# A change to a kernel

A Trainium2 kernel in Tile for eight cores. Each change is traced through the code before it is run; then its result is given, and at the end why.

## The inputs

From the reference program:

~~~python
kernel_name = 'mk_adaln_d1_jaxref_r4_4d9074'
~~~

The reference program's inputs, by name, type and shape, before any split over the cores:

~~~text
L0_attn_x: bfloat16 [4, 1024, 256]
L0_attn_Wq: bfloat16 [256, 256]
L0_attn_Wv: bfloat16 [256, 256]
L0_attn_Wo: bfloat16 [256, 256]
L0_attn_Wg: bfloat16 [256, 256]
L0_attn_beta: bfloat16 [16]
L0_attn_ln_gamma: bfloat16 [256]
L0_attn_ln_beta: bfloat16 [256]
L0_ffn_Wg: bfloat16 [256, 8]
L0_ffn_bg: bfloat16 [8]
L0_ffn_W1: bfloat16 [8, 256, 1024]
L0_ffn_b1: bfloat16 [8, 1024]
L0_ffn_W2: bfloat16 [8, 1024, 256]
L0_ffn_b2: bfloat16 [8, 256]
L0_c: bfloat16 [4, 256]
L0_wmod: bfloat16 [256, 1536]
~~~

## The kernel

This version passes the check below. Parts that the changes do not touch are left out, as marked.

~~~python
import numpy as np
import concourse.bass as bass
from concourse import mybir
from concourse.kernels.custom_comms.operand import get_peer_info
from concourse.libnrt import PhysicalAddress, logical_to_physical_core_id
BF = mybir.dt.bfloat16
F32 = mybir.dt.float32
I32 = mybir.dt.int32
U32 = mybir.dt.uint32
I16 = mybir.dt.int16
ALU = mybir.AluOpType
ACT = mybir.ActivationFunctionType
AX = mybir.AxisListType
D = 256
NT = 4
E = 8
FF = 1024
N0 = 160
NR = N0 - 128
BS = 64
NOV = 3
NBX = 12
W = E * N0
BIG = 512.0
CAP = 1229.0
GROUPS = [list(range(8))]
PIECES = ((0,), (1,), (2,), (3,))
def _rank_pa(arm, r):
    phys = logical_to_physical_core_id(arm.logical - arm.logical % 8 + r, arm.node_id_4)
    return PhysicalAddress.from_phys(phys, node_id=arm.node_id_4)
def input_shard_spec():
    return {
        "L0_attn_x": (("core_a", "core_b"), None, None),
        "L0_c": (("core_a", "core_b"), None),
    }
# ... lines 36 to 38 left out
    ident = np.eye(128)
    ut = (p[:, None] < p[None, :]).astype(np.float64)
    ones = np.ones((128, 128))
    cd = np.eye(128) - 1.0 / 256
    co = np.full((128, 128), -1.0 / 256)
# ... lines 44 to 59 left out
def kernel(tc, ins, outs):
    nc = tc.nc
    V, S, G, T = nc.vector, nc.scalar, nc.gpsimd, nc.tensor
# ... lines 63 to 69 left out
    with ExitStack() as st:
        cp = st.enter_context(tc.tile_pool(name="const", bufs=1))
        wp = st.enter_context(tc.tile_pool(name="work", bufs=3))
        sta = ExitStack()
        ap = sta.enter_context(tc.tile_pool(name="att", bufs=1))
        ps = sta.enter_context(tc.tile_pool(name="ps", bufs=6, space=bass.MemoryType.PSUM))
        psm = sta.enter_context(tc.tile_pool(name="psm", bufs=1, space=bass.MemoryType.PSUM))
        cnt_i = [0]
        cur = [cp]
        def sb(shape, dt=F32, name=None, pool=None):
            pool = pool or cur[0]
            cnt_i[0] += 1
            return pool.tile(shape, dt, name=(name or "t") + str(cnt_i[0]))
        def pst(shape, dt=F32):
            cnt_i[0] += 1
            return ps.tile(shape, dt, tag="g", name="g" + str(cnt_i[0]))
        warm = sb([128, 1], F32, "warm")
        V.memset(warm[:], 0.0)
        S.activation(out=warm[:], in_=warm[:], func=ACT.Gelu_apprx_tanh)
        x_prev = sb([128, NT, D], BF, "xp")
        nc.scalar.dma_start(out=x_prev[:], in_=x_in[0, 0:512, :].rearrange("(i p) d -> p i d", p=128))
        bet16 = sb([16, 1], BF, "b16")
        nc.scalar.dma_start(out=bet16[:], in_=ins["L0_attn_beta"].rearrange("(p o) -> p o", o=1))
        ccol = sb([128, 2], BF, "cc")
        nc.scalar.dma_start(out=ccol[:], in_=ins["L0_c"][0, :].rearrange("(k p) -> p k", p=128))
        x_own = sb([128, NT, D], BF, "xo")
        nc.sync.dma_start(out=x_own[:], in_=x_in[0, bass.ds(half * 512, 512), :].rearrange("(i p) d -> p i d", p=128))
        base = sb([128, 768], BF, "base")
        nc.sync.dma_start(out=base[:], in_=base_d[:, :])
        ident, ut, ones = base[:, 0:128], base[:, 128:256], base[:, 256:384]
        cd, co = base[:, 384:512], base[:, 512:640]
        ranku = base[:, 640:768]
        cur[0] = ap
        wmod = sb([128, 2, 1536], BF, "wmod")
        wmv = ins["L0_wmod"].rearrange("(k p) d -> p k d", p=128)
        nc.sync.dma_start(out=wmod[:, :, 0:768], in_=wmv[:, :, 0:768])
        wnat = {}
        for nm in ("Wv", "Wg", "Wq"):
            wnat[nm] = sb([128, 2, D], BF, nm)
            nc.sync.dma_start(out=wnat[nm][:], in_=ins["L0_attn_" + nm].rearrange("(k p) d -> p k d", p=128))
        nc.sync.dma_start(out=wmod[:, :, 768:1536], in_=wmv[:, :, 768:1536])
        wnat["Wo"] = sb([128, 2, D], BF, "Wo")
        nc.sync.dma_start(out=wnat["Wo"][:], in_=ins["L0_attn_Wo"].rearrange("(k p) d -> p k d", p=128))
        cur[0] = cp
        onesf = sb([128, 512], F32, "onesf")
        G.memset(onesf[:], 1.0)
# ... lines 116 to 119 left out
        G.iota(hsi[:], [[1, 16], [0, 16]], base=0, channel_multiplier=-1)
        G.tensor_scalar(out=hs[:], in0=hsi[:], scalar1=0.0, scalar2=None, op0=ALU.is_equal)
        sel16 = hs[:].rearrange("h a b -> h (a b)")
        gbcol = sb([128, 2, 2], BF, "gb")
        nc.sync.dma_start(out=gbcol[:, 0, :], in_=ins["L0_attn_ln_gamma"].rearrange("(k p) -> p k", p=128))
        nc.sync.dma_start(out=gbcol[:, 1, :], in_=ins["L0_attn_ln_beta"].rearrange("(k p) -> p k", p=128))
        core = sb([128, 192], F32, "core")
        nc.sync.dma_start(out=core[:], in_=core_d[bass.ds(pid, 1), :, :].rearrange("o p f -> (o p) f"))
# ... lines 128 to 144 left out
        onecol = sb([128, 1], BF, "onec")
        G.memset(onecol[:], 1.0 / 256)
        def rstd_of(var_ap, n, eng=G, floor=False):
            ve = sb([128, n], F32, "ve")
            if floor:
                eng.tensor_scalar(out=ve[:], in0=var_ap, scalar1=0.0, scalar2=1e-5, op0=ALU.max, op1=ALU.add)
            else:
                eng.tensor_scalar(out=ve[:], in0=var_ap, scalar1=1e-5, scalar2=None, op0=ALU.add)
            r = sb([128, n], F32, "rs")
            G.tensor_tensor(out=r[:], in0=ve[:], in1=mhalf[:, 0:n], op=ALU.pow)
            return r
        def stats(xs):
            stt = sb([128, NT, 6], F32, "st")
            mv = sb([128, NT, 2], F32, "mv")
            for i in range(NT):
                V.bn_stats(out=stt[:, i, :], in_=xs[:, i, :])
                V.bn_aggr(out=mv[:, i, :], in_=stt[:, i, :])
            return mv
        def normalize(xs, mean, r):
            nmr = sb([128, NT], F32, "nmr")
            V.scalar_tensor_tensor(out=nmr[:], in0=mean, scalar=-1.0, in1=r[:], op0=ALU.mult, op1=ALU.mult)
            xn_ = sb([128, NT, D], BF, "xn")
            for i in (0, 2, 1, 3):
                if i < 2:
                    V.tensor_scalar(out=xn_[:, i, :], in0=xs[:, i, :], scalar1=r[:, i : i + 1], scalar2=nmr[:, i : i + 1], op0=ALU.mult, op1=ALU.add)
                else:
                    S.activation(out=xn_[:, i, :], in_=xs[:, i, :], func=ACT.Identity, scale=r[:, i : i + 1], bias=nmr[:, i : i + 1])
            return xn_
        def transpose_rows(xn_, scale, bias):
            hT_ = sb([128, 2, 512], BF, "hT")
            for k in range(2):
                tp_ = pst([128, 512], BF)
                for i in range(NT):
                    T.transpose(tp_[:, i * 128 : (i + 1) * 128], xn_[:, i, k * 128 : (k + 1) * 128], ident)
                if k == 0:
                    S.activation(out=hT_[:, k, :], in_=tp_[:], func=ACT.Identity, scale=scale[:, k : k + 1], bias=bias[:, k : k + 1])
                else:
                    V.tensor_scalar(out=hT_[:, k, :], in0=tp_[:], scalar1=scale[:, k : k + 1], scalar2=bias[:, k : k + 1], op0=ALU.mult, op1=ALU.add)
            return hT_
        def tanh(out, in_, scale):
            S.activation(out=out, in_=in_, func=ACT.Tanh, scale=scale)
        cur[0] = ap
        lam16 = sb([16, 1], F32, "l16")
        tanh(lam16[:], bet16[:], 0.5)
        tcol = sb([128, 2], F32, "tc")
        tanh(tcol[:], ccol[:], 0.5)
        mv = stats(x_own)
        r1 = rstd_of(mv[:, :, 1], NT, V)
        V.tensor_scalar(out=lam16[:], in0=lam16[:], scalar1=0.5, scalar2=0.5, op0=ALU.mult, op1=ALU.add)
        s2 = sb([128, 2], F32, "s2")
        V.scalar_tensor_tensor(out=s2[:], in0=tcol[:], scalar=1.0, in1=ccol[:], op0=ALU.add, op1=ALU.mult)
        sc = sb([128, 2], BF, "sc")
        S.activation(out=sc[:], in_=s2[:], func=ACT.Copy, scale=0.5)
        pwr = sb([16, 512], BF, "pwr")
        V.memset(pwr[:, 511:512], 1.0)
        V.tensor_tensor_scan(out=pwr[:, 0:511][:, ::-1], data0=lam16[:].to_broadcast([16, 511]), data1=onesf[0:16, 1:512], initial=1.0, op0=ALU.mult, op1=ALU.mult)
        wt_ps = pst([128, NT, 16], BF)
        for i in range(NT):
            T.transpose(wt_ps[:, i, :], pwr[:, i * 128 : (i + 1) * 128], ident[0:16, 0:16])
        mvp = stats(x_prev)
        rp = rstd_of(mvp[:, :, 1], NT, V)
        nmp = sb([128, NT], F32, "nmp")
        V.tensor_scalar(out=nmp[:], in0=mvp[:, :, 0], scalar1=-1.0, scalar2=None, op0=ALU.mult)
        wt = sb([128, 3, NT, 16], BF, "wt")
        S.copy(out=wt[:, 0], in_=wt_ps[:])
        xn = normalize(x_own, mv[:, :, 0], r1)
        mcol = sb([128, 12], F32, "mcol", cp)
        mc_ps = psm.tile([128, 12], F32, name="mc_ps", tag="sm")
        def modcols(blks):
            for blk in blks:
                for k in range(2):
                    T.matmul(mc_ps[:, blk : blk + 1], lhsT=wmod[:, k, blk * 128 : (blk + 1) * 128], rhs=sc[:, k : k + 1], start=(k == 0), stop=(k == 1))
            b0, b1_ = blks[0], blks[-1] + 1
            V.tensor_copy(out=mcol[:, b0:b1_], in_=mc_ps[:, b0:b1_])
        modcols(range(0, 6))
        V.tensor_scalar(out=mcol[:, 2:4], in0=mcol[:, 2:4], scalar1=1.0, scalar2=None, op0=ALU.add)
        sa, ca1 = mcol[:, 0:2], mcol[:, 2:4]
        sbt, cb1 = mcol[:, 6:8], mcol[:, 8:10]
        wT = {}
        def wtrans(nm):
            wT[nm] = sb([128, 2, D], BF, nm + "T")
            tp = pst([128, 2, D], BF)
            for k in range(2):
                for m in range(2):
                    T.transpose(tp[:, k, m * 128 : (m + 1) * 128], wnat[nm][:, m, k * 128 : (k + 1) * 128], ident)
            S.copy(out=wT[nm][:], in_=tp[:])
        for nm in ("Wv", "Wg", "Wq"):
            wtrans(nm)
        lamc = sb([128, 2], F32, "lamc", cp)
        lm_ps = psm.tile([128, 2], F32, name="lm_ps", tag="sm2")
        for j in range(2):
            T.matmul(lm_ps[:, j : j + 1], lhsT=sel16[:, j * 128 : (j + 1) * 128], rhs=lam16[:], start=True, stop=True)
        S.copy(out=lamc[:], in_=lm_ps[:])
        V.tensor_tensor(out=wt[:, 1], in0=wt_ps[:], in1=rp[:].unsqueeze(2).to_broadcast([128, NT, 16]), op=ALU.mult)
        V.tensor_tensor(out=wt[:, 2], in0=wt[:, 1], in1=nmp[:].unsqueeze(2).to_broadcast([128, NT, 16]), op=ALU.mult)
        hT = transpose_rows(xn, ca1, sa)
        def proj(nm, j):
            o = pst([128, 512])
            for k in range(2):
                T.matmul(o[:], lhsT=wT[nm][:, k, j * 128 : (j + 1) * 128], rhs=hT[:, k, :], start=(k == 0), stop=(k == 1))
            return o
        hp_ps = psm.tile([128, 48], F32, name="hp_ps", tag="sm2")
        for k in range(2):
            for i in range(NT):
                T.matmul(hp_ps[:, k * 16 : (k + 1) * 16], lhsT=x_prev[:, i, k * 128 : (k + 1) * 128], rhs=wt[:, 1, i, :], start=(i == 0), stop=False)
            for i in range(NT):
                T.matmul(hp_ps[:, k * 16 : (k + 1) * 16], lhsT=ones, rhs=wt[:, 2, i, :], start=False, stop=(i == NT - 1))
        for i in range(NT):
            T.matmul(hp_ps[:, 32:48], lhsT=ones, rhs=wt[:, 0, i, :], start=(i == 0), stop=(i == NT - 1))
        hp = sb([128, 2, 16], BF, "hp")
        saw = sb([128, 2, 16], F32, "saw")
        for k in range(2):
            S.activation(out=saw[:, k, :], in_=hp_ps[:, 32:48], func=ACT.Copy, scale=sa[:, k : k + 1])
            V.scalar_tensor_tensor(out=hp[:, k, :], in0=hp_ps[:, k * 16 : (k + 1) * 16], scalar=ca1[:, k : k + 1], in1=saw[:, k, :], op0=ALU.mult, op1=ALU.add)
        v_ps = [proj("Wv", 0), proj("Wv", 1)]
        cv_ps = psm.tile([128, 2, 16], F32, name="cv_ps", tag="sm2")
        for j in range(2):
            for k in range(2):
                T.matmul(cv_ps[:, j, :], lhsT=wT["Wv"][:, k, j * 128 : (j + 1) * 128], rhs=hp[:, k, :], start=(k == 0), stop=(k == 1))
        carry = sb([128, 2], F32, "carry")
        cvm = sb([128, 2, 16], F32, "cvm")
        for j in range(2):
            V.scalar_tensor_tensor(out=cvm[:, j, :], in0=cv_ps[:, j, :], scalar=1.0, in1=core[:, j * 16 : (j + 1) * 16], op0=ALU.mult, op1=ALU.mult, accum_out=carry[:, j : j + 1])
        state = sb([128, 2, 512], BF, "state")
        y = sb([128, 2, 512], BF, "y")
        gate = sb([128, 2, 512], BF, "gate")
        qs = sb([128, 2, 512], BF, "qs")
        th = sb([128, 2, 512], BF, "th")
        gsb = sb([128, 2, 512], BF, "gsb")
        for j in range(2):
            g_ps = proj("Wg", j)
            tanh(th[:, j, :], g_ps[:], 0.5)
            S.copy(out=gsb[:, j, :], in_=g_ps[:])
            G.tensor_tensor(out=th[:, j, :], in0=th[:, j, :], in1=gsb[:, j, :], op=ALU.mult)
            G.tensor_tensor(out=gate[:, j, :], in0=th[:, j, :], in1=gsb[:, j, :], op=ALU.add)
        for j in range(2):
            V.tensor_tensor_scan(out=state[:, j, :], data0=lamc[:, j : j + 1].to_broadcast([128, 512]), data1=v_ps[j][:], initial=carry[:, j : j + 1], op0=ALU.mult, op1=ALU.add)
            q_ps = proj("Wq", j)
            S.copy(out=qs[:, j, :], in_=q_ps[:])
            V.tensor_tensor(out=y[:, j, :], in0=state[:, j, :], in1=qs[:, j, :], op=ALU.mult)
        yc_ps = []
        z = sb([128, 2, 512], BF, "z")
        yc2 = sb([128, 2, 512], BF, "yc2")
        for j in range(2):
            yc = pst([128, 512])
            for k in range(2):
                T.matmul(yc[:], lhsT=(cd if k == j else co), rhs=y[:, k, :], start=(k == 0), stop=(k == 1))
            S.activation(out=yc2[:, j, :], in_=yc[:], func=ACT.Square)
            yc_ps.append(yc)
        for j in range(2):
            V.tensor_tensor(out=z[:, j, :], in0=gate[:, j, :], in1=yc_ps[j][:], op=ALU.mult)
        modcols(range(6, 10))
        V.tensor_scalar(out=mcol[:, 8:10], in0=mcol[:, 8:10], scalar1=1.0, scalar2=None, op0=ALU.add)
        gac = sb([128, 3, 2], F32, "gac")
        G.tensor_scalar(out=gac[:, 0, :], in0=mcol[:, 4:6], scalar1=0.0, scalar2=2.0, op0=ALU.is_ge, op1=ALU.mult)
        G.tensor_scalar(out=gac[:, 0, :], in0=gac[:, 0, :], scalar1=-1.0, scalar2=None, op0=ALU.add)
        G.tensor_tensor(out=gac[:, 1, :], in0=gac[:, 0, :], in1=mcol[:, 4:6], op=ALU.mult)
        G.tensor_scalar(out=gac[:, 1, :], in0=gac[:, 1, :], scalar1=0.25, scalar2=0.5, op0=ALU.max, op1=ALU.mult)
        G.tensor_tensor(out=gac[:, 2, :], in0=gac[:, 0, :], in1=gac[:, 1, :], op=ALU.mult)
        wos = sb([128, 2, D], BF, "wos")
        for m in range(2):
            G.tensor_scalar(out=wos[:, m, :], in0=wnat["Wo"][:, m, :], scalar1=gac[:, 2, m : m + 1], scalar2=None, op0=ALU.mult)
        wogb = sb([128, 2, 2, D], BF, "wogb")
        gbf = sb([128, 2, 2], F32, "gbf")
        G.tensor_copy(out=gbf[:], in_=gbcol[:])
        tp = pst([128, 2, D], BF)
        for k in range(2):
            for m in range(2):
                T.transpose(tp[:, k, m * 128 : (m + 1) * 128], wos[:, m, k * 128 : (k + 1) * 128], ident)
        for w in range(2):
            for k in range(2):
                S.activation(out=wogb[:, w, k, :], in_=tp[:, k, :], func=ACT.Copy, scale=gbf[:, w, k : k + 1])
        var_ps = psm.tile([128, NT], F32, name="var_ps", tag="sm")
        for i in range(NT):
            for k in range(2):
                T.matmul(var_ps[:, i : i + 1], lhsT=yc2[:, k, i * 128 : (i + 1) * 128], rhs=onecol[:], start=(k == 0), stop=(k == 1))
        r2 = rstd_of(var_ps[:], NT, V)
        x1 = sb([128, NT, D], F32, "x1", cp)
        xs = sb([128, 2, NT], F32, "xs")
        junk = sb([128, D], F32, "junk")
        for i in range(NT):
            cps = pst([128, D])
            T.matmul(cps[:], lhsT=ident, rhs=x_own[:, i, :], start=True, stop=False)
            for k in range(2):
                T.matmul(cps[:], lhsT=gate[:, k, i * 128 : (i + 1) * 128], rhs=wogb[:, 1, k, :], start=False, stop=(k == 1))
            csb = wp.tile([128, D], F32, name="csb", bufs=4)
            S.copy(out=csb[:], in_=cps[:])
            aps = pst([128, D])
            for k in range(2):
                T.matmul(aps[:], lhsT=z[:, k, i * 128 : (i + 1) * 128], rhs=wogb[:, 0, k, :], start=(k == 0), stop=(k == 1))
            V.scalar_tensor_tensor(out=x1[:, i, :], in0=aps[:], scalar=r2[:, i : i + 1], in1=csb[:], op0=ALU.mult, op1=ALU.add, accum_out=xs[:, 0, i : i + 1])
            S.activation(out=junk[:], in_=x1[:, i, :], func=ACT.Square, accum_out=xs[:, 1, i : i + 1])
        cur[0] = cp
        mean2 = sb([128, NT], F32, "mean2")
        V.tensor_scalar(out=mean2[:], in0=xs[:, 0, :], scalar1=1.0 / 256, scalar2=None, op0=ALU.mult)
        msq = sb([128, NT], F32, "msq")
        V.scalar_tensor_tensor(out=msq[:], in0=xs[:, 0, :], scalar=1.0 / 65536, in1=xs[:, 0, :], op0=ALU.mult, op1=ALU.mult)
        var2 = sb([128, NT], F32, "var2")
        V.scalar_tensor_tensor(out=var2[:], in0=xs[:, 1, :], scalar=1.0 / 256, in1=msq[:], op0=ALU.mult, op1=ALU.subtract)
        r3 = rstd_of(var2[:], NT, G, True)
        xn2 = normalize(x1, mean2[:], r3)
        h2T = transpose_rows(xn2, cb1, sbt)
        lg_ps = psm.tile([128, NT, E], F32, name="lg_ps", tag="sm")
        for i in range(NT):
            for k in range(2):
                T.matmul(lg_ps[:, i, :], lhsT=h2T[:, k, i * 128 : (i + 1) * 128], rhs=wr[:, k, :], start=(k == 0), stop=False)
            T.matmul(lg_ps[:, i, :], lhsT=ones, rhs=bg[:], start=False, stop=True)
        mx = sb([128, NT, 8], F32, "mx")
        mi = sb([128, NT, 8], U32, "mi")
# ... lines 354 to 357 left out
        oh = sb([128, NT, 2, E], BF, "oh")
        io8 = small[:, 0:8].unsqueeze(1).unsqueeze(1).to_broadcast([128, NT, 2, E])
        V.tensor_tensor(out=oh[:], in0=mi[:, :, 0:2].unsqueeze(3).to_broadcast([128, NT, 2, E]), in1=io8, op=ALU.is_equal)
        sel = sb([128, NT, E], BF, "sel")
        V.tensor_tensor(out=sel[:], in0=oh[:, :, 0, :], in1=oh[:, :, 1, :], op=ALU.add)
        re_ps = psm.tile([128, NT + 1, E], F32, name="re_ps", tag="sm2")
        for i in range(NT):
            for j in range(i + 1):
                T.matmul(re_ps[:, i, :], lhsT=(ranku if j == i else ones), rhs=sel[:, j, :], start=(j == 0), stop=(j == i))
        for j in range(NT):
            T.matmul(re_ps[:, NT, :], lhsT=ones, rhs=sel[:, j, :], start=(j == 0), stop=(j == NT - 1))
        rank = sb([128, NT + 1, E], F32, "rank")
        V.tensor_copy(out=rank[:], in_=re_ps[:])
        n8 = rank[:, NT, :]
        tot_ps = psm.tile([128, 16], F32, name="tot_ps", tag="sm")
        for i in range(NT):
            T.matmul(tot_ps[:], lhsT=ones, rhs=oh[:, i].rearrange("p k e -> p (k e)"), start=(i == 0), stop=(i == NT - 1))
        tot = sb([128, 16], F32, "tot")
        S.copy(out=tot[:], in_=tot_ps[:])
        scb = sb([128, 2, 128], BF, "scb")
        G.tensor_copy(out=scb[:], in_=sc[:].unsqueeze(2).to_broadcast([128, 2, 128]))
        mr_ps = pst([128, D])
        for k in range(2):
            T.matmul(mr_ps[:], lhsT=scb[:, k, :], rhs=wmod[:, k, 1280:1536], start=(k == 0), stop=(k == 1))
        gbx = sb([128, 3, D], F32, "gbx")
        S.copy(out=gbx[:, 0, :], in_=mr_ps[:])
        G.tensor_scalar(out=gbx[:, 1, :], in0=gbx[:, 0, :], scalar1=0.0, scalar2=2.0, op0=ALU.is_ge, op1=ALU.mult)
        G.tensor_scalar(out=gbx[:, 1, :], in0=gbx[:, 1, :], scalar1=-1.0, scalar2=None, op0=ALU.add)
        G.tensor_tensor(out=gbx[:, 2, :], in0=gbx[:, 1, :], in1=gbx[:, 0, :], op=ALU.mult)
        G.tensor_scalar(out=gbx[:, 2, :], in0=gbx[:, 2, :], scalar1=0.25, scalar2=None, op0=ALU.max)
        G.tensor_tensor(out=gbx[:, 0, :], in0=gbx[:, 2, :], in1=gbx[:, 1, :], op=ALU.mult)
        gbrow = gbx[:, 0, :]
        b1c = sb([128, E, 8], F32, "b1c")
        b1p = pst([128, 64], BF)
        T.transpose(b1p[:], b1n[:], ident[0:64, 0:64])
        S.copy(out=b1c[:].rearrange("p e f -> p (e f)"), in_=b1p[:])
        sta.close()
        pacc = st.enter_context(tc.tile_pool(name="pacc", bufs=1, space=bass.MemoryType.PSUM))
        pg = st.enter_context(tc.tile_pool(name="pg", bufs=1, space=bass.MemoryType.PSUM))
        ph = st.enter_context(tc.tile_pool(name="ph", bufs=2, space=bass.MemoryType.PSUM))
        py = st.enter_context(tc.tile_pool(name="py", bufs=2, space=bass.MemoryType.PSUM))
        pq = st.enter_context(tc.tile_pool(name="pq", bufs=1, space=bass.MemoryType.PSUM))
        xgp = st.enter_context(tc.tile_pool(name="xgp", bufs=5))
        htp = st.enter_context(tc.tile_pool(name="htp", bufs=5))
# ... lines 402 to 411 left out
        def build(e):
            Ps[e] = xgp.tile([128, NT, N0], BF, name="P")
            for i in range(NT):
                eng = G if i == 3 and e > 0 else V
                eng.tensor_scalar(out=Ps[e][:, i, :], in0=iota[:, 0:N0], scalar1=rank[:, i, e : e + 1], scalar2=None, op0=ALU.is_equal)
        def gather(key, pv, n):
            gp = pg.tile([128, 2, N0], F32, name="gp")
            xg = xgp.tile([128, 2, N0], BF, name="xg")
            for k in range(2):
                for i in range(NT):
                    T.matmul(gp[:, k, 0:n], lhsT=xn2[:, i, k * 128 : (k + 1) * 128], rhs=pv(i), start=(k + i == 0), stop=(i == NT - 1), skip_group_check=True)
                    yield
                V.tensor_scalar(out=xg[:, k, 0:n], in0=gp[:, k, 0:n], scalar1=cb1[:, k : k + 1], scalar2=sbt[:, k : k + 1], op0=ALU.mult, op1=ALU.add)
            xgs[key] = xg
        def up(xg, n, w, bias, out):
            for f in range(8):
                if f % 3 == 0:
                    h_ps = ph.tile([128, 3, N0], F32, name="h_ps")
                for k in range(2):
                    T.matmul(h_ps[:, f % 3, 0:n], lhsT=w(k, f), rhs=xg[:, k, 0:n], start=(f % 3 + k == 0), stop=(k == 1), skip_group_check=True)
                S.activation(out=out(f), in_=h_ps[:, f % 3, 0:n], func=ACT.Gelu_apprx_tanh, bias=bias(f))
                yield
        def run(*gens):
            gens = list(gens)
            while gens:
                for g in list(gens):
                    if next(g, 0) == 0:
                        gens.remove(g)
# ... lines 440 to 442 left out
        build(1)
        nreg = [None]
        ex, inc = sb([128, E], F32, "ex"), sb([128, E], F32, "inc")
        eji = sb([128, NBX + 1], I32, "eji")
# ... lines 447 to 452 left out
        def oregs():
            cmpn = sb([128, E, 8], F32, "cmpn")
            V.tensor_tensor(out=cmpn[:], in0=n8.unsqueeze(2).to_broadcast([128, E, 8]), in1=small[:, 8:16].unsqueeze(1).to_broadcast([128, E, 8]), op=ALU.is_gt)
            nb = sb([128, E], F32, "nb")
            V.tensor_reduce(out=nb[:], in_=cmpn[:], op=ALU.add, axis=AX.X)
            V.tensor_tensor_scan(out=inc[:], data0=onesf[:, 0:8], data1=nb[:], initial=0.0, op0=ALU.mult, op1=ALU.add)
            V.tensor_tensor(out=ex[:], in0=inc[:], in1=nb[:], op=ALU.subtract)
            jio = small[:, 16 : 16 + NBX].unsqueeze(2).to_broadcast([128, NBX, E])
# ... lines 461 to 476 left out
        def bsl(j):
            j = min(j, NOV)
            return slice(j * BS, (j + 1) * BS)
        def oprep(j, onehot, rows_):
            t1 = wp.tile([128, NT, E], F32, name="t1")
            V.tensor_tensor(out=t1[:], in0=rows_, in1=onehot.unsqueeze(1).to_broadcast([128, NT, E]), op=ALU.mult)
            V.tensor_reduce(out=oc[:, :, j], in_=t1[:], op=ALU.add, axis=AX.X)
            if j < NOV:
                V.tensor_scalar(out=oc[:, :, j], in0=oc[:, :, j], scalar1=-64.0 * j, scalar2=None, op0=ALU.add)
            t2 = wp.tile([128, 8, E], F32, name="t2")
            V.tensor_tensor(out=t2[:], in0=b1c[:].rearrange("p e f -> p f e"), in1=onehot.unsqueeze(1).to_broadcast([128, 8, E]), op=ALU.mult)
            V.tensor_reduce(out=b1o[:, j, :], in_=t2[:], op=ALU.add, axis=AX.X)
            for i in range(NT):
                V.tensor_scalar(out=Po[:, i, bsl(j)], in0=iota[:, N0 : N0 + BS], scalar1=oc[:, i, j : j + 1], scalar2=None, op0=ALU.is_equal)
        acc_ps = pacc.tile([128, NT, D], F32, name="acc_ps", tag="acc")
        Gt = sb([128, NT, E], BF, "Gt")
        b2g = sb([8, D], BF, "b2g")
        G.tensor_tensor(out=b2g[:], in0=b2[:], in1=gbrow[0:8, :], op=ALU.mult)
        def capacity():
# ... lines 496 to 502 left out
            cu_ps = pq.tile([128, NT + 2, 16], F32, name="cu_ps", tag="ct")
            def ohr(i):
                return oh[:, i, :, :].rearrange("p k e -> p (k e)")
# ... lines 506 to 524 left out
            gT_ps = pq.tile([8, 512], BF, name="gT_ps", tag="ct")
# ... lines 526 to 531 left out
        def ctile(pv, n, out):
            ct_ps = pq.tile([128, 512], BF, name="ct_ps", tag="ct")
            for i in range(NT):
                T.transpose(ct_ps[0:n, i * 128 : (i + 1) * 128], pv(i), ident)
                if i % 2:
                    yield
            ct = wp.tile([128, 512], BF, name="ct")
            V.tensor_copy(out=ct[0:n, :], in_=ct_ps[0:n, :])
            out.append(ct)
        def combine(ct, n, y):
            for i in range(NT):
                T.matmul(acc_ps[:, i, :], lhsT=ct[0:n, i * 128 : (i + 1) * 128], rhs=y[0:n, :], start=False, stop=False, skip_group_check=True)
                yield
        def main_down(e):
            o = []
            yield from ctile(lambda i: Ps[e][:, i, 0:128], 128, o)
            yp = py.tile([128, 264], F32, name="yp")
            for i in range(NT):
                T.matmul(yp[:, 256:257], lhsT=Ps[e][:, i, 0:128], rhs=Gt[:, i, e : e + 1], start=(i == 0), stop=(i == NT - 1), skip_group_check=True)
            gs = wp.tile([128, 1], F32, name="gs")
# ... lines 552 to 556 left out
            y = wp.tile([128, D], BF, name="ye")
# ... lines 558 to 560 left out
        def cols_down(pv, parts, n, gate):
            o = []
            yield from ctile(pv, n, o)
            yt_ps = py.tile([128, 264], F32, name="yp")
# ... lines 565 to 574 left out
            yt = wp.tile([128, 2, 128], BF, name="yt")
# ... lines 576 to 578 left out
            yr_ps = pq.tile([128, D], BF, name="yr_ps", tag="ct")
            for m in range(2):
                T.transpose(yr_ps[0:c, m * 128 : (m + 1) * 128], yt[:, m, 0:c], ident)
            y = wp.tile([128, D], BF, name="ye")
# ... lines 583 to 586 left out
        def obl_down(grp, w2f):
# ... lines 588 to 590 left out
            def gate(ps_):
                gv = ps_[0:n, 256:264]
                for i in range(NT):
                    T.matmul(gv, lhsT=Po[:, i, c0 : c0 + n], rhs=Gt[:, i, :], start=False, stop=(i == NT - 1), skip_group_check=True)
                gs = wp.tile([128, 1], F32, name="gs")
                gm = wp.tile([128, E], F32, name="gm")
                for q, j in enumerate(grp):
                    r = slice(q * BS, (q + 1) * BS)
                    V.scalar_tensor_tensor(out=gm[r, :], in0=ps_[r, 256:264], scalar=1.0, in1=oe[r, j, :], op0=ALU.mult, op1=ALU.mult, accum_out=gs[r, :])
                return gs
            return cols_down(lambda i: Po[:, i, c0 : c0 + n], parts, n, gate)
        def rem_down(g):
            es = range(4 * g, 4 * g + 4)
            parts = [(lambda f, x=x: hts[x][:, f, 128:N0], NR, lambda f, m, x=x: w2[:, x, f, m * 128 : (m + 1) * 128]) for x in es]
            def gate(ps_):
                for i in range(NT):
                    T.matmul(ps_[:, 256:260], lhsT=Pr[:, i, g * 128 : (g + 1) * 128], rhs=Gt[:, i, 4 * g : 4 * g + 4], start=False, stop=(i == NT - 1), skip_group_check=True)
                gs = wp.tile([128, 1], F32, name="gs")
                gm = wp.tile([128, E], F32, name="gm")
                V.scalar_tensor_tensor(out=gm[:, 0:4], in0=ps_[:, 256:260], scalar=1.0, in1=small[:, 28:32], op0=ALU.mult, op1=ALU.mult, accum_out=gs[:])
                return gs
            return cols_down(lambda i: Pr[:, i, g * 128 : (g + 1) * 128], parts, 128, gate)
        def w1s(j, k, f):
            return w1o[:, j, k, f * 128 : (f + 1) * 128]
        def w2s(j, f, m):
            return w2o[:, j, f, m * 128 : (m + 1) * 128]
        def main_up(e):
            hts[e] = htp.tile([128, 8, N0], BF, name="ht")
            return up(xgs.pop(e), N0, lambda k, f: w1[:, e, k, f * 128 : (f + 1) * 128], lambda f: b1c[:, e, f : f + 1], lambda f: hts[e][:, f, :])
        def o_up(j, w1f):
            return up(xgs.pop(8 + j), BS, lambda k, f: w1f(j, k, f), lambda f: b1o[:, j, f : f + 1], lambda f: hto[:, f, bsl(j)])
        def o_gather(j):
            return gather(8 + j, lambda i: Po[:, i, bsl(j)], BS)
        units = [0, 1, 2, 3, 4, 8, 5, 9, 6, 10, 7]
        side = []
        def pull(n):
            while n > 0 and side:
                if next(side[0], 0) == 0:
                    side.pop(0)
                else:
                    n -= 1
# ... lines 632 to 667 left out
        with tc.If(nreg[0] > NOV):
# ... lines 669 to 672 left out
            with tc.For_i(0, nreg[0] - NOV):
                lej = wp.tile([128, E], F32, name="lej")
                V.tensor_scalar(out=lej[:], in0=incj[:], scalar1=0.0, scalar2=None, op0=ALU.is_le)
                ejf = wp.tile([128, 1], F32, name="ejf")
                V.tensor_reduce(out=ejf[:], in_=lej[:], op=ALU.add, axis=AX.X)
                ejx = wp.tile([128, 1], I32, name="ejx")
# ... lines 679 to 719 left out
~~~

## The check

Each version is built for the chip and then run in the instruction-level simulator with its race detector on. The run must end, and the outputs must be finite and agree with the reference within bounds. A version can fail by a data race, a semaphore race, a deadlock, NaN or inf, wrong values, a read of memory that it has not written, or a refusal by the build. The simulator fills memory that was never written with NaN and refuses most reads of bytes that still belong to an earlier tile. Tile gives a tile its slot at its first write; tiles of one tag take their slots in the order in which the code first writes them, while other ready work may be reordered; a deadlock over slots is found when the kernel is built. The race detector takes semaphore waits and drains, with what follows from them, as order. Queue order serves between TensorE's matmuls and transposes, except in the row-tile case below; on another engine it does not order a compute instruction's write after an earlier compute instruction's read, whatever the distance. It also counts as data races, when nothing orders them, two engines on one PSUM bank and 32-partition quadrant, reads included; two matmuls from different row tiles of one tiling mode into one bank and quadrant; and two Pool instructions in which different Q7 cores both read or both write the same 16 partitions, the cores being counted from each operand's start partition. A wait on an engine's compute instruction covers its earlier compute instructions. Most reads of SBUF or PSUM bytes last written under another tensor's name are refused, padding included.

## Change 1, to the kernel above

~~~diff
--- before.py
+++ after.py
@@ -160,141 +160,131 @@
                 V.bn_stats(out=stt[:, i, :], in_=xs[:, i, :])
                 V.bn_aggr(out=mv[:, i, :], in_=stt[:, i, :])
             return mv
-        def normalize(xs, mean, r):
-            nmr = sb([128, NT], F32, "nmr")
-            V.scalar_tensor_tensor(out=nmr[:], in0=mean, scalar=-1.0, in1=r[:], op0=ALU.mult, op1=ALU.mult)
-            xn_ = sb([128, NT, D], BF, "xn")
-            for i in (0, 2, 1, 3):
-                if i < 2:
-                    V.tensor_scalar(out=xn_[:, i, :], in0=xs[:, i, :], scalar1=r[:, i : i + 1], scalar2=nmr[:, i : i + 1], op0=ALU.mult, op1=ALU.add)
-                else:
-                    S.activation(out=xn_[:, i, :], in_=xs[:, i, :], func=ACT.Identity, scale=r[:, i : i + 1], bias=nmr[:, i : i + 1])
-            return xn_
-        def transpose_rows(xn_, scale, bias):
-            hT_ = sb([128, 2, 512], BF, "hT")
-            for k in range(2):
-                tp_ = pst([128, 512], BF)
-                for i in range(NT):
-                    T.transpose(tp_[:, i * 128 : (i + 1) * 128], xn_[:, i, k * 128 : (k + 1) * 128], ident)
-                if k == 0:
-                    S.activation(out=hT_[:, k, :], in_=tp_[:], func=ACT.Identity, scale=scale[:, k : k + 1], bias=bias[:, k : k + 1])
-                else:
-                    V.tensor_scalar(out=hT_[:, k, :], in0=tp_[:], scalar1=scale[:, k : k + 1], scalar2=bias[:, k : k + 1], op0=ALU.mult, op1=ALU.add)
-            return hT_
         def tanh(out, in_, scale):
             S.activation(out=out, in_=in_, func=ACT.Tanh, scale=scale)
         cur[0] = ap
+        ET = mybir.EngineType
+        man = st.enter_context(ExitStack())
+        man.enter_context(tc.manual_schedule(engines={ET.DVE, ET.Activation, ET.Pool, ET.PE}))
+        def affine(out, in_, a_, b_, eng=V):
+            eng.tensor_scalar(out=out, in0=in_, scalar1=a_, scalar2=b_, op0=ALU.mult, op1=ALU.add)
         lam16 = sb([16, 1], F32, "l16")
         tanh(lam16[:], bet16[:], 0.5)
         tcol = sb([128, 2], F32, "tc")
         tanh(tcol[:], ccol[:], 0.5)
-        mv = stats(x_own)
-        r1 = rstd_of(mv[:, :, 1], NT, V)
-        V.tensor_scalar(out=lam16[:], in0=lam16[:], scalar1=0.5, scalar2=0.5, op0=ALU.mult, op1=ALU.add)
-        s2 = sb([128, 2], F32, "s2")
-        V.scalar_tensor_tensor(out=s2[:], in0=tcol[:], scalar=1.0, in1=ccol[:], op0=ALU.add, op1=ALU.mult)
-        sc = sb([128, 2], BF, "sc")
-        S.activation(out=sc[:], in_=s2[:], func=ACT.Copy, scale=0.5)
+        affine(lam16[:], lam16[:], 0.5, 0.5)
         pwr = sb([16, 512], BF, "pwr")
         V.memset(pwr[:, 511:512], 1.0)
         V.tensor_tensor_scan(out=pwr[:, 0:511][:, ::-1], data0=lam16[:].to_broadcast([16, 511]), data1=onesf[0:16, 1:512], initial=1.0, op0=ALU.mult, op1=ALU.mult)
+        xps = sb([128, 2, NT], F32, "xps")
+        junk = sb([128, D], F32, "junk")
+        def psums(i):
+            S.activation(out=junk[:], in_=x_prev[:, i, :], func=ACT.Copy, accum_out=xps[:, 0, i : i + 1])
+            S.activation(out=junk[:], in_=x_prev[:, i, :], func=ACT.Square, accum_out=xps[:, 1, i : i + 1])
+        psums(0)
+        s2 = sb([128, 2], F32, "s2")
+        V.scalar_tensor_tensor(out=s2[:], in0=tcol[:], scalar=1.0, in1=ccol[:], op0=ALU.add, op1=ALU.mult)
+        mv = stats(x_own)
+        psums(1)
+        sc = sb([128, 2], BF, "sc")
+        S.activation(out=sc[:], in_=s2[:], func=ACT.Copy, scale=0.5)
         wt_ps = pst([128, NT, 16], BF)
         for i in range(NT):
             T.transpose(wt_ps[:, i, :], pwr[:, i * 128 : (i + 1) * 128], ident[0:16, 0:16])
-        mvp = stats(x_prev)
-        rp = rstd_of(mvp[:, :, 1], NT, V)
-        nmp = sb([128, NT], F32, "nmp")
-        V.tensor_scalar(out=nmp[:], in0=mvp[:, :, 0], scalar1=-1.0, scalar2=None, op0=ALU.mult)
+        r1 = rstd_of(mv[:, :, 1], NT, V)
+        psums(2)
         wt = sb([128, 3, NT, 16], BF, "wt")
-        S.copy(out=wt[:, 0], in_=wt_ps[:])
-        xn = normalize(x_own, mv[:, :, 0], r1)
+        psums(3)
         mcol = sb([128, 12], F32, "mcol", cp)
         mc_ps = psm.tile([128, 12], F32, name="mc_ps", tag="sm")
-        def modcols(blks):
+        def modmm(mc_ps, blks):
             for blk in blks:
                 for k in range(2):
                     T.matmul(mc_ps[:, blk : blk + 1], lhsT=wmod[:, k, blk * 128 : (blk + 1) * 128], rhs=sc[:, k : k + 1], start=(k == 0), stop=(k == 1))
-            b0, b1_ = blks[0], blks[-1] + 1
-            V.tensor_copy(out=mcol[:, b0:b1_], in_=mc_ps[:, b0:b1_])
-        modcols(range(0, 6))
+        modmm(mc_ps, range(0, 6))
+        V.tensor_copy(out=mcol[:, 0:6], in_=mc_ps[:, 0:6])
         V.tensor_scalar(out=mcol[:, 2:4], in0=mcol[:, 2:4], scalar1=1.0, scalar2=None, op0=ALU.add)
         sa, ca1 = mcol[:, 0:2], mcol[:, 2:4]
         sbt, cb1 = mcol[:, 6:8], mcol[:, 8:10]
+        msp = sb([128, NT], F32, "msp")
+        V.scalar_tensor_tensor(out=msp[:], in0=xps[:, 0, :], scalar=1.0 / 65536, in1=xps[:, 0, :], op0=ALU.mult, op1=ALU.mult)
         wT = {}
+        wtp = {}
         def wtrans(nm):
             wT[nm] = sb([128, 2, D], BF, nm + "T")
-            tp = pst([128, 2, D], BF)
+            wtp[nm] = pst([128, 2, D], BF)
             for k in range(2):
                 for m in range(2):
-                    T.transpose(tp[:, k, m * 128 : (m + 1) * 128], wnat[nm][:, m, k * 128 : (k + 1) * 128], ident)
-            S.copy(out=wT[nm][:], in_=tp[:])
-        for nm in ("Wv", "Wg", "Wq"):
-            wtrans(nm)
-        lamc = sb([128, 2], F32, "lamc", cp)
+                    T.transpose(wtp[nm][:, k, m * 128 : (m + 1) * 128], wnat[nm][:, m, k * 128 : (k + 1) * 128], ident)
+        def wevac(nm):
+            S.copy(out=wT[nm][:], in_=wtp[nm][:])
+        wtrans("Wv")
+        wevac("Wv")
+        wtrans("Wg")
+        nmr = sb([128, NT], F32, "nmr")
+        V.scalar_tensor_tensor(out=nmr[:], in0=mv[:, :, 0], scalar=-1.0, in1=r1[:], op0=ALU.mult, op1=ALU.mult)
+        xn = sb([128, NT, D], BF, "xn")
+        def norm(xs_, i, out, r, nm):
+            if i < 2:
+                V.tensor_scalar(out=out[:, i, :], in0=xs_[:, i, :], scalar1=r[:, i : i + 1], scalar2=nm[:, i : i + 1], op0=ALU.mult, op1=ALU.add)
+            else:
+                S.activation(out=out[:, i, :], in_=xs_[:, i, :], func=ACT.Identity, scale=r[:, i : i + 1], bias=nm[:, i : i + 1])
+        for i in range(NT):
+            norm(x_own, i, xn, r1, nmr)
+        varp = sb([128, NT], F32, "varp")
+        V.scalar_tensor_tensor(out=varp[:], in0=xps[:, 1, :], scalar=1.0 / 256, in1=msp[:], op0=ALU.mult, op1=ALU.subtract)
+        rp = rstd_of(varp[:], NT, V, True)
         lm_ps = psm.tile([128, 2], F32, name="lm_ps", tag="sm2")
         for j in range(2):
             T.matmul(lm_ps[:, j : j + 1], lhsT=sel16[:, j * 128 : (j + 1) * 128], rhs=lam16[:], start=True, stop=True)
+        lamc = sb([128, 2], F32, "lamc", cp)
         S.copy(out=lamc[:], in_=lm_ps[:])
+        wtrans("Wq")
+        def transpose_rows(xn_, scale, bias):
+            hT_ = sb([128, 2, 512], BF, "hT")
+            tps = [pst([128, 512], BF), pst([128, 512], BF)]
+            for k in range(2):
+                for i in range(NT):
+                    T.transpose(tps[k][:, i * 128 : (i + 1) * 128], xn_[:, i, k * 128 : (k + 1) * 128], ident)
+            S.activation(out=hT_[:, 0, :], in_=tps[0][:], func=ACT.Identity, scale=scale[:, 0:1], bias=bias[:, 0:1])
+            V.tensor_scalar(out=hT_[:, 1, :], in0=tps[1][:], scalar1=scale[:, 1:2], scalar2=bias[:, 1:2], op0=ALU.mult, op1=ALU.add)
+            return hT_
         V.tensor_tensor(out=wt[:, 1], in0=wt_ps[:], in1=rp[:].unsqueeze(2).to_broadcast([128, NT, 16]), op=ALU.mult)
+        nmp = sb([128, NT], F32, "nmp")
+        V.tensor_scalar(out=nmp[:], in0=xps[:, 0, :], scalar1=-1.0 / 256, scalar2=None, op0=ALU.mult)
+        V.tensor_copy(out=wt[:, 0], in_=wt_ps[:])
         V.tensor_tensor(out=wt[:, 2], in0=wt[:, 1], in1=nmp[:].unsqueeze(2).to_broadcast([128, NT, 16]), op=ALU.mult)
         hT = transpose_rows(xn, ca1, sa)
+        hp_ps = psm.tile([128, 48], F32, name="hp_ps", tag="sm2")
+        for i in range(NT):
+            T.matmul(hp_ps[:, 32:48], lhsT=ones, rhs=wt[:, 0, i, :], start=(i == 0), stop=(i == NT - 1))
+        for k in range(2):
+            for i in range(NT):
+                T.matmul(hp_ps[:, k * 16 : (k + 1) * 16], lhsT=x_prev[:, i, k * 128 : (k + 1) * 128], rhs=wt[:, 1, i, :], start=(i == 0), stop=False)
+            for i in range(NT):
+                T.matmul(hp_ps[:, k * 16 : (k + 1) * 16], lhsT=ones, rhs=wt[:, 2, i, :], start=False, stop=(i == NT - 1))
+        hp = sb([128, 2, 16], BF, "hp")
+        saw = sb([128, 2, 16], F32, "saw")
+        for k in range(2):
+            V.tensor_scalar(out=saw[:, k, :], in0=hp_ps[:, 32:48], scalar1=sa[:, k : k + 1], scalar2=None, op0=ALU.mult)
+        for k in range(2):
+            V.scalar_tensor_tensor(out=hp[:, k, :], in0=hp_ps[:, k * 16 : (k + 1) * 16], scalar=ca1[:, k : k + 1], in1=saw[:, k, :], op0=ALU.mult, op1=ALU.add)
         def proj(nm, j):
             o = pst([128, 512])
             for k in range(2):
                 T.matmul(o[:], lhsT=wT[nm][:, k, j * 128 : (j + 1) * 128], rhs=hT[:, k, :], start=(k == 0), stop=(k == 1))
             return o
-        hp_ps = psm.tile([128, 48], F32, name="hp_ps", tag="sm2")
-        for k in range(2):
-            for i in range(NT):
-                T.matmul(hp_ps[:, k * 16 : (k + 1) * 16], lhsT=x_prev[:, i, k * 128 : (k + 1) * 128], rhs=wt[:, 1, i, :], start=(i == 0), stop=False)
-            for i in range(NT):
-                T.matmul(hp_ps[:, k * 16 : (k + 1) * 16], lhsT=ones, rhs=wt[:, 2, i, :], start=False, stop=(i == NT - 1))
-        for i in range(NT):
-            T.matmul(hp_ps[:, 32:48], lhsT=ones, rhs=wt[:, 0, i, :], start=(i == 0), stop=(i == NT - 1))
-        hp = sb([128, 2, 16], BF, "hp")
-        saw = sb([128, 2, 16], F32, "saw")
-        for k in range(2):
-            S.activation(out=saw[:, k, :], in_=hp_ps[:, 32:48], func=ACT.Copy, scale=sa[:, k : k + 1])
-            V.scalar_tensor_tensor(out=hp[:, k, :], in0=hp_ps[:, k * 16 : (k + 1) * 16], scalar=ca1[:, k : k + 1], in1=saw[:, k, :], op0=ALU.mult, op1=ALU.add)
-        v_ps = [proj("Wv", 0), proj("Wv", 1)]
-        cv_ps = psm.tile([128, 2, 16], F32, name="cv_ps", tag="sm2")
+        wevac("Wg")
+        v_ps = [proj("Wv", 0)]
+        cv_ps = psm.tile([128, 2, 16], F32, name="cv_ps", tag="sm")
         for j in range(2):
             for k in range(2):
                 T.matmul(cv_ps[:, j, :], lhsT=wT["Wv"][:, k, j * 128 : (j + 1) * 128], rhs=hp[:, k, :], start=(k == 0), stop=(k == 1))
+        v_ps.append(proj("Wv", 1))
         carry = sb([128, 2], F32, "carry")
         cvm = sb([128, 2, 16], F32, "cvm")
         for j in range(2):
             V.scalar_tensor_tensor(out=cvm[:, j, :], in0=cv_ps[:, j, :], scalar=1.0, in1=core[:, j * 16 : (j + 1) * 16], op0=ALU.mult, op1=ALU.mult, accum_out=carry[:, j : j + 1])
-        state = sb([128, 2, 512], BF, "state")
-        y = sb([128, 2, 512], BF, "y")
-        gate = sb([128, 2, 512], BF, "gate")
-        qs = sb([128, 2, 512], BF, "qs")
-        th = sb([128, 2, 512], BF, "th")
-        gsb = sb([128, 2, 512], BF, "gsb")
-        for j in range(2):
-            g_ps = proj("Wg", j)
-            tanh(th[:, j, :], g_ps[:], 0.5)
-            S.copy(out=gsb[:, j, :], in_=g_ps[:])
-            G.tensor_tensor(out=th[:, j, :], in0=th[:, j, :], in1=gsb[:, j, :], op=ALU.mult)
-            G.tensor_tensor(out=gate[:, j, :], in0=th[:, j, :], in1=gsb[:, j, :], op=ALU.add)
-        for j in range(2):
-            V.tensor_tensor_scan(out=state[:, j, :], data0=lamc[:, j : j + 1].to_broadcast([128, 512]), data1=v_ps[j][:], initial=carry[:, j : j + 1], op0=ALU.mult, op1=ALU.add)
-            q_ps = proj("Wq", j)
-            S.copy(out=qs[:, j, :], in_=q_ps[:])
-            V.tensor_tensor(out=y[:, j, :], in0=state[:, j, :], in1=qs[:, j, :], op=ALU.mult)
-        yc_ps = []
-        z = sb([128, 2, 512], BF, "z")
-        yc2 = sb([128, 2, 512], BF, "yc2")
-        for j in range(2):
-            yc = pst([128, 512])
-            for k in range(2):
-                T.matmul(yc[:], lhsT=(cd if k == j else co), rhs=y[:, k, :], start=(k == 0), stop=(k == 1))
-            S.activation(out=yc2[:, j, :], in_=yc[:], func=ACT.Square)
-            yc_ps.append(yc)
-        for j in range(2):
-            V.tensor_tensor(out=z[:, j, :], in0=gate[:, j, :], in1=yc_ps[j][:], op=ALU.mult)
-        modcols(range(6, 10))
-        V.tensor_scalar(out=mcol[:, 8:10], in0=mcol[:, 8:10], scalar1=1.0, scalar2=None, op0=ALU.add)
         gac = sb([128, 3, 2], F32, "gac")
         G.tensor_scalar(out=gac[:, 0, :], in0=mcol[:, 4:6], scalar1=0.0, scalar2=2.0, op0=ALU.is_ge, op1=ALU.mult)
         G.tensor_scalar(out=gac[:, 0, :], in0=gac[:, 0, :], scalar1=-1.0, scalar2=None, op0=ALU.add)
@@ -302,47 +292,96 @@
         G.tensor_scalar(out=gac[:, 1, :], in0=gac[:, 1, :], scalar1=0.25, scalar2=0.5, op0=ALU.max, op1=ALU.mult)
         G.tensor_tensor(out=gac[:, 2, :], in0=gac[:, 0, :], in1=gac[:, 1, :], op=ALU.mult)
         wos = sb([128, 2, D], BF, "wos")
+        gbf = sb([128, 2, 2], F32, "gbf")
+        G.tensor_copy(out=gbf[:], in_=gbcol[:])
+        state = sb([128, 2, 512], BF, "state")
+        y = sb([128, 2, 512], BF, "y")
+        gate = sb([128, 2, 512], BF, "gate")
+        qs = sb([128, 2, 512], BF, "qs")
+        th = sb([128, 2, 512], BF, "th")
+        gsb = sb([128, 512], BF, "gsb")
+        wevac("Wq")
+        def scan(j):
+            V.tensor_tensor_scan(out=state[:, j, :], data0=lamc[:, j : j + 1].to_broadcast([128, 512]), data1=v_ps[j][:], initial=carry[:, j : j + 1], op0=ALU.mult, op1=ALU.add)
+        scan(0)
+        scan(1)
+        g_ps = [proj("Wg", 0)]
+        q_ps = [proj("Wq", 0)]
+        tanh(th[:, 0, :], g_ps[0][:], 0.5)
+        S.copy(out=gsb[:], in_=g_ps[0][:])
+        G.tensor_tensor(out=th[:, 0, :], in0=th[:, 0, :], in1=gsb[:], op=ALU.mult)
+        G.tensor_tensor(out=gate[:, 0, :], in0=th[:, 0, :], in1=gsb[:], op=ALU.add)
         for m in range(2):
             G.tensor_scalar(out=wos[:, m, :], in0=wnat["Wo"][:, m, :], scalar1=gac[:, 2, m : m + 1], scalar2=None, op0=ALU.mult)
+        S.copy(out=qs[:, 0, :], in_=q_ps[0][:])
+        q_ps.append(proj("Wq", 1))
+        g_ps.append(proj("Wg", 1))
+        S.copy(out=qs[:, 1, :], in_=q_ps[1][:])
+        tanh(th[:, 1, :], g_ps[1][:], 0.5)
+        for j in range(2):
+            V.tensor_tensor(out=y[:, j, :], in0=state[:, j, :], in1=qs[:, j, :], op=ALU.mult)
+        V.scalar_tensor_tensor(out=gate[:, 1, :], in0=th[:, 1, :], scalar=1.0, in1=g_ps[1][:], op0=ALU.add, op1=ALU.mult)
+        mc2_ps = psm.tile([128, 12], F32, name="mc2_ps", tag="sm")
+        modmm(mc2_ps, range(6, 10))
+        z = sb([128, 2, 512], BF, "z")
+        yc2 = sb([128, 2, 512], BF, "yc2")
+        yc_ps = [pst([128, 512]), pst([128, 512])]
+        for k in range(2):
+            for j in range(2):
+                T.matmul(yc_ps[j][:], lhsT=(cd if k == j else co), rhs=y[:, k, :], start=(k == 0), stop=(k == 1))
         wogb = sb([128, 2, 2, D], BF, "wogb")
-        gbf = sb([128, 2, 2], F32, "gbf")
-        G.tensor_copy(out=gbf[:], in_=gbcol[:])
+        for j in range(2):
+            S.activation(out=yc2[:, j, :], in_=yc_ps[j][:], func=ACT.Square)
         tp = pst([128, 2, D], BF)
         for k in range(2):
             for m in range(2):
                 T.transpose(tp[:, k, m * 128 : (m + 1) * 128], wos[:, m, k * 128 : (k + 1) * 128], ident)
-        for w in range(2):
+        var_ps = psm.tile([128, NT], F32, name="var_ps", tag="sm2")
+        for i in range(NT):
+            for k in range(2):
+                T.matmul(var_ps[:, i : i + 1], lhsT=yc2[:, k, i * 128 : (i + 1) * 128], rhs=onecol[:], start=(k == 0), stop=(k == 1))
+        V.tensor_copy(out=mcol[:, 6:10], in_=mc2_ps[:, 6:10])
+        V.tensor_scalar(out=mcol[:, 8:10], in0=mcol[:, 8:10], scalar1=1.0, scalar2=None, op0=ALU.add)
+        for j in range(2):
+            V.tensor_tensor(out=z[:, j, :], in0=gate[:, j, :], in1=yc_ps[j][:], op=ALU.mult)
+        r2 = rstd_of(var_ps[:], NT, V)
+        for w in (1, 0):
             for k in range(2):
                 S.activation(out=wogb[:, w, k, :], in_=tp[:, k, :], func=ACT.Copy, scale=gbf[:, w, k : k + 1])
-        var_ps = psm.tile([128, NT], F32, name="var_ps", tag="sm")
-        for i in range(NT):
-            for k in range(2):
-                T.matmul(var_ps[:, i : i + 1], lhsT=yc2[:, k, i * 128 : (i + 1) * 128], rhs=onecol[:], start=(k == 0), stop=(k == 1))
-        r2 = rstd_of(var_ps[:], NT, V)
         x1 = sb([128, NT, D], F32, "x1", cp)
         xs = sb([128, 2, NT], F32, "xs")
-        junk = sb([128, D], F32, "junk")
-        for i in range(NT):
-            cps = pst([128, D])
-            T.matmul(cps[:], lhsT=ident, rhs=x_own[:, i, :], start=True, stop=False)
-            for k in range(2):
-                T.matmul(cps[:], lhsT=gate[:, k, i * 128 : (i + 1) * 128], rhs=wogb[:, 1, k, :], start=False, stop=(k == 1))
-            csb = wp.tile([128, D], F32, name="csb", bufs=4)
-            S.copy(out=csb[:], in_=cps[:])
-            aps = pst([128, D])
-            for k in range(2):
-                T.matmul(aps[:], lhsT=z[:, k, i * 128 : (i + 1) * 128], rhs=wogb[:, 0, k, :], start=(k == 0), stop=(k == 1))
-            V.scalar_tensor_tensor(out=x1[:, i, :], in0=aps[:], scalar=r2[:, i : i + 1], in1=csb[:], op0=ALU.mult, op1=ALU.add, accum_out=xs[:, 0, i : i + 1])
+        csb = sb([128, NT, D], F32, "csb")
+        cps, aps = [], []
+        for h_ in range(2):
+            cps.append(pst([128, 2, D]))
+            for i in range(2):
+                t_ = 2 * h_ + i
+                T.matmul(cps[h_][:, i, :], lhsT=ident, rhs=x_own[:, t_, :], start=True, stop=False)
+                for k in range(2):
+                    T.matmul(cps[h_][:, i, :], lhsT=gate[:, k, t_ * 128 : (t_ + 1) * 128], rhs=wogb[:, 1, k, :], start=False, stop=(k == 1))
+            S.copy(out=csb[:, 2 * h_ : 2 * h_ + 2, :], in_=cps[h_][:])
+        for h_ in range(2):
+            aps.append(pst([128, 2, D]))
+            for i in range(2):
+                t_ = 2 * h_ + i
+                for k in range(2):
+                    T.matmul(aps[h_][:, i, :], lhsT=z[:, k, t_ * 128 : (t_ + 1) * 128], rhs=wogb[:, 0, k, :], start=(k == 0), stop=(k == 1))
+        for i in range(NT):
+            V.scalar_tensor_tensor(out=x1[:, i, :], in0=aps[i // 2][:, i % 2, :], scalar=r2[:, i : i + 1], in1=csb[:, i, :], op0=ALU.mult, op1=ALU.add, accum_out=xs[:, 0, i : i + 1])
             S.activation(out=junk[:], in_=x1[:, i, :], func=ACT.Square, accum_out=xs[:, 1, i : i + 1])
         cur[0] = cp
-        mean2 = sb([128, NT], F32, "mean2")
-        V.tensor_scalar(out=mean2[:], in0=xs[:, 0, :], scalar1=1.0 / 256, scalar2=None, op0=ALU.mult)
         msq = sb([128, NT], F32, "msq")
         V.scalar_tensor_tensor(out=msq[:], in0=xs[:, 0, :], scalar=1.0 / 65536, in1=xs[:, 0, :], op0=ALU.mult, op1=ALU.mult)
+        mean2 = sb([128, NT], F32, "mean2")
+        V.tensor_scalar(out=mean2[:], in0=xs[:, 0, :], scalar1=-1.0 / 256, scalar2=None, op0=ALU.mult)
         var2 = sb([128, NT], F32, "var2")
         V.scalar_tensor_tensor(out=var2[:], in0=xs[:, 1, :], scalar=1.0 / 256, in1=msq[:], op0=ALU.mult, op1=ALU.subtract)
         r3 = rstd_of(var2[:], NT, G, True)
-        xn2 = normalize(x1, mean2[:], r3)
+        nm2 = sb([128, NT], F32, "nm2")
+        V.tensor_tensor(out=nm2[:], in0=mean2[:], in1=r3[:], op=ALU.mult)
+        xn2 = sb([128, NT, D], BF, "xn2")
+        for i in range(NT):
+            norm(x1, i, xn2, r3, nm2)
         h2T = transpose_rows(xn2, cb1, sbt)
         lg_ps = psm.tile([128, NT, E], F32, name="lg_ps", tag="sm")
         for i in range(NT):
@@ -374,6 +413,7 @@
             T.matmul(tot_ps[:], lhsT=ones, rhs=oh[:, i].rearrange("p k e -> p (k e)"), start=(i == 0), stop=(i == NT - 1))
         tot = sb([128, 16], F32, "tot")
         S.copy(out=tot[:], in_=tot_ps[:])
+        man.close()
         scb = sb([128, 2, 128], BF, "scb")
         G.tensor_copy(out=scb[:], in_=sc[:].unsqueeze(2).to_broadcast([128, 2, 128]))
         mr_ps = pst([128, D])
~~~

### Trace

1. Hunks, in order.
 - `normalize` and `transpose_rows` leave their old places. `tc.manual_schedule(engines={ET.DVE, ET.Activation, ET.Pool, ET.PE})` is entered, so the four compute engines take the written order until `man.close()` after `tot`.
 - x_prev statistics move from `stats` to ScalarE sums in `xps`, with `junk` as the dump.
 - `wtrans` splits into transposes and `wevac`; `wt[:, 0]` is copied by VectorE.
 - `hp_ps` groups are reordered; `saw` moves to VectorE; `cv_ps` moves from tag "sm2" to "sm".
 - `gsb` shrinks to [128, 512]; gate j=1 is one VectorE op reading PSUM; `yc_ps` loops k outside j.
 - Columns 6 to 9 of the modulation go to a new `mc2_ps` ("sm"); `var_ps` moves to "sm2".
 - `cps`/`aps` become two [128, 2, D] tiles each; `csb` moves from `wp` to `ap`.
 - - `mean2` is negated, `nm2` is new, and `norm` replaces `normalize`.

2. Banks. "g" has 6 slots, and "sm" and "sm2" have one each: 8 banks of 2 KiB. `cps` at [128, 2, 256] fp32 is 2048 bytes, one bank. It fits.

3. Does fixed order with 6 "g" slots deadlock? First writes in order: 1 `wt_ps`, 2 Wv, 3 Wg, 4 Wq, 5 and 6 `tps`, 7 and 8 `v_ps`, 9 `g_ps[0]`, 10 `q_ps[0]`, 11 `q_ps[1]`, 12 `g_ps[1]`, 13 and 14 `yc_ps`, 15 `tp`, 16 and 17 `cps`, 18 and 19 `aps`, 20 and 21 the second `tps`.
 - 7 needs 1: its readers `wt[:, 1]` and `wt[:, 0]` are written earlier.
 - 8 needs 2: `wevac("Wv")` is earlier.
 - 9 needs 3: `wevac("Wg")` stands before `v_ps = [proj("Wv", 0)]`.
 - For 10, 4 is released: `wevac("Wq")` stands before `scan(0)`.
 - 11 and 12 need 5 and 6: both hT evacuations are inside `transpose_rows`.
 - 13 and 14 need 7 and 8: `scan(0)`, `scan(1)` are earlier.
 - 15 needs 9: `S.copy(out=gsb[:], ...)` is earlier.
 - 16 and 17 need 10 and 11: both `qs` copies are earlier.
 - 18 needs 12: tanh and the VectorE gate op are earlier.
 - 19 needs 13: Square and `z` are earlier.
 - 20 and 21 need 14 and 15: `z[:, 1]` and the four `wogb` activations are earlier.
 Every release precedes its claimant in the text, so each wait points backwards and no cycle forms.

4. The single-slot tags. "sm": `mc_ps` is read only by `V.tensor_copy(out=mcol[:, 0:6], ...)`, before `cv_ps`; `cvm` reads `cv_ps` before `mc2_ps`; `mcol[:, 6:10]` is copied before `lg_ps`; then `tot_ps`. "sm2": `lm_ps` is read by `S.copy(out=lamc[:]...)` before `hp_ps`; `hp` is formed before `var_ps`; `r2` reads that before `re_ps`. All backward.

5. Could an engine's own queue block on something later in that queue? VectorE at `mcol` waits for `modmm`, which waits for `sc` on ScalarE, which waits for `s2`, earlier on VectorE. `msp` waits for `psums(3)`, which needs only `x_prev` and ScalarE. `nmr` waits for the `r1` pow on GpSimd, whose `ve` is earlier. ScalarE's `norm` for i=2 waits for `nmr`, and `lamc` needs `lm_ps`, which waits for no later ScalarE work. Closed.

6. Does interleaving `yc_ps` destroy a partial sum? `first_mm` clears a whole bank. The order is (k0,j0), (k0,j1), (k1,j0), (k1,j1), but `yc_ps = [pst([128, 512]), pst([128, 512])]` gives two live tiles in two banks. For j=0, `cd` meets k=0 and `co` meets k=1, as before.

7. Shared banks elsewhere. `hp_ps` runs the 32:48 group to its end, then columns 0:16, then 16:32. Later starts clear bits only, and no earlier group adds again. `cps[h_]` finishes i=0 (identity, k=0, k=1) before i=1 starts; `aps` is alike. The Trainium skill's PSUM page states that `first_mm` clears bits and not data, so finished columns survive.

8. PSUM bank conflicts. `g_ps[1]` is read by ScalarE tanh and by VectorE, but the VectorE op reads `th[:, 1, :]`, the tanh's result. `yc_ps[j]` is read by ScalarE Square and by VectorE `z`, with no data link; Tile serializes any same-bank pair of two engines within a tensor. `wt_ps`, `hp_ps` and `aps` are read by VectorE alone, `tp` and `cps` by ScalarE alone. No unordered pair is left.

9. Operand rules. The gate op has `in0=th` in SBUF and `in1=g_ps[1]` in PSUM: one PSUM input. `cvm`, `z` and `x1` also have one. The new GpSimd operands are SBUF: `gsb`, `th`, `gac`, and `ve` for pow. `rstd_of(var_ps[:], NT, V)` reads PSUM on VectorE. `accum_out` goes to fp32 `xps`. Start partitions are 0.

10. Values of the x_prev statistics. Copy accumulates the sum and Square the sum of squares; msp = sum²/65536, varp = sumsq/256 − msp, floored at 0 before 1e-5. nmp = −sum/256, the negative mean. `wt[:, 2]` = wt1·nmp as before. This differs from bn_stats only by fp32 rounding.

11. Is the sign of `mean2` consistent? It is now −sum/256, and `nm2 = mean2 * r3` = −mean·rstd, the bias `norm` adds. `nmr` uses `scalar=-1.0` with the positive `mv` mean. `msq` uses `xs` directly. Consistent.

12. Gate and reused buffers. j=0: th·g, then + g. j=1: (th+1)·g, the same function, with g unrounded. `gsb` now serves only j=0. `wogb` w=1 precedes w=0, but all four blocks are written before `cps` begins. `csb[:, 2 * h_ : 2 * h_ + 2, :]` covers all four rows, and `aps[i // 2][:, i % 2, :]` maps i=0,1,2,3 to (0,0), (0,1), (1,0), (1,1), matching `t_`.

13. Unwritten reads. `sbt` and `cb1` are slices named early; columns 6:10 are copied and 8:10 raised by 1 before `transpose_rows(xn2, cb1, sbt)`. `mc2_ps` is written at 6:10 and read at 6:10. `xps` columns 0 to 3 are all written before `msp`. `wt` parts 0, 1 and 2 are written before `hp_ps`. `junk` is written repeatedly but never read. Its rewrites are tracked by Tile.

14. Space. `csb` adds 4 KiB to `ap` while `wp` loses 4 × 1 KiB, and `gsb` loses 1 KiB. `ap` closes before the later pools, which gain room. The signature of `manual_schedule` is unseen; nothing printed contradicts its use.

15. Forecast. No fault was found in slots, banks, order, operands or arithmetic. The riskiest new access is 12, `g_ps[1]`, read by two engines and recycled by `aps[0]` under fixed order; `in0=th[:, 1, :]` orders the readers, and the gate op precedes the claim. The version is expected to pass.

Verdict before the run: it passes the check (chance of passing: 83 in 100).

### Result

The version passed the check.

## Why change 1 passed

A near version deadlocked:

~~~text
concourse.bass_interp.DeadlockException: Deadlock detected!
Tile cv_ps_326 (needed by I-327, InstMatmult from kernel.py::281) is waiting for a slot of tag 'sm' of pool 'psm' (bufs=1); all of that tag's slots are held by mc_ps_224.
If the tiles on a line above must be live at the same time, raise bufs= for their tag or give some of them another tag.
Core 0, ins I-328, InstMatmult from kernel.py::281 deadlocked waiting for instruction I-327, InstMatmult from kernel.py::281 to start in instruction I-328
Core 0, ins I-329, InstMatmult from kernel.py::281 deadlocked waiting for instruction I-328, InstMatmult from kernel.py::281 to start in instruction I-329
[cut]
~~~

From that version to this one (the hunks that bear on the fault; 3 others are left out):

~~~diff
--- before.py
+++ after.py
@@ -198,9 +198,9 @@
         mcol = sb([128, 12], F32, "mcol", cp)
         mc_ps = psm.tile([128, 12], F32, name="mc_ps", tag="sm")
-        def modmm(blks):
+        def modmm(mc_ps, blks):
             for blk in blks:
                 for k in range(2):
                     T.matmul(mc_ps[:, blk : blk + 1], lhsT=wmod[:, k, blk * 128 : (blk + 1) * 128], rhs=sc[:, k : k + 1], start=(k == 0), stop=(k == 1))
-        modmm(range(0, 6))
+        modmm(mc_ps, range(0, 6))
         V.tensor_copy(out=mcol[:, 0:6], in_=mc_ps[:, 0:6])
         V.tensor_scalar(out=mcol[:, 2:4], in0=mcol[:, 2:4], scalar1=1.0, scalar2=None, op0=ALU.add)
@@ -322,5 +322,6 @@
             V.tensor_tensor(out=y[:, j, :], in0=state[:, j, :], in1=qs[:, j, :], op=ALU.mult)
         V.scalar_tensor_tensor(out=gate[:, 1, :], in0=th[:, 1, :], scalar=1.0, in1=g_ps[1][:], op0=ALU.add, op1=ALU.mult)
-        modmm(range(6, 10))
+        mc2_ps = psm.tile([128, 12], F32, name="mc2_ps", tag="sm")
+        modmm(mc2_ps, range(6, 10))
         z = sb([128, 2, 512], BF, "z")
         yc2 = sb([128, 2, 512], BF, "yc2")
@@ -340,5 +341,5 @@
             for k in range(2):
                 T.matmul(var_ps[:, i : i + 1], lhsT=yc2[:, k, i * 128 : (i + 1) * 128], rhs=onecol[:], start=(k == 0), stop=(k == 1))
-        V.tensor_copy(out=mcol[:, 6:10], in_=mc_ps[:, 6:10])
+        V.tensor_copy(out=mcol[:, 6:10], in_=mc2_ps[:, 6:10])
         V.tensor_scalar(out=mcol[:, 8:10], in0=mcol[:, 8:10], scalar1=1.0, scalar2=None, op0=ALU.add)
         for j in range(2):
~~~

The riskiest place is tag "sm", with one slot (`bufs=1`), under the written order that `tc.manual_schedule` fixes. `cv_ps` takes that slot between the two groups of modulation matmuls. The second group writes a new tile, `mc2_ps = psm.tile([128, 12], F32, name="mc2_ps", tag="sm")`, so the last reader of `mc_ps` is `V.tensor_copy(out=mcol[:, 0:6], in_=mc_ps[:, 0:6])`, written before `cv_ps`. The slot then passes from `mc_ps` to `cv_ps`, `mc2_ps` and `lg_ps`, each release written before the next claim.

The near version ran `modmm(range(6, 10))` on the old `mc_ps` and read `mc_ps[:, 6:10]` later still. `mc_ps` therefore stayed live past `cv_ps`. The `cv_ps` matmuls come before that second `modmm` in TensorE's order, so the slot could be freed only by work behind its claimant. The message reports the held slot: `cv_ps_326`, needed by I-327, waits for tag 'sm', "all of that tag's slots are held by mc_ps_224", and I-328 and I-329 queue behind. The rule comes from the message and the code.

The three hunks printed above remove the cycle.

On a chip. No chip run of this version is shown, and a pass in the simulator leaves that open.

The trace in hindsight. The forecast was right. Step 4 decided it: `mc_ps` "is read only by" the early copy, before `cv_ps`, and `cvm` reads `cv_ps` before `mc2_ps`; step 3's count of 21 "g" tiles over six slots also holds for the printed code up to `man.close()`. Step 15 named `g_ps[1]` as riskiest, though the near run broke at the "sm" slot that step 4 closes. Step 4's "All backward" rests for `lg_ps` before `tot_ps` on readers in left-out lines, and step 14 left the signature of `manual_schedule` open; the pass settles both for the build and the simulator.

To carry over. When a change fixes the written order of the engines, follow each single-slot PSUM tag and check that the last read of every tile is written before the next tile's first write. Under such an order, a tile filled in two parts by one engine deadlocks if that engine first writes another tile of its single-slot tag between them.
